# A change to a kernel

A Trainium2 kernel in raw Bass. Each change is traced through the code before it is run; then its result is given, and at the end why.

## The inputs

From the reference program:

~~~python
kernel_name = 'mk_cond_seq_d1_seqx_r2_45b632'
~~~

The reference program's inputs, by name, type and shape:

~~~text
x: float32 [2, 2048, 512]
cond_1024: float32 [2, 512]
L0_cond_Wqkv: float32 [512, 1536]
L0_cond_Wproj: float32 [512, 512]
L0_cond_bproj: float32 [512]
L0_cond_W1: float32 [512, 2048]
L0_cond_b1: float32 [2048]
L0_cond_W2: float32 [2048, 512]
L0_cond_b2: float32 [512]
L0_cond_g1: float32 [512]
L0_cond_be1: float32 [512]
L0_cond_g2: float32 [512]
L0_cond_be2: float32 [512]
L0_cond_Wada: float32 [512, 3072]
L0_cond_bada: float32 [3072]
~~~

## The kernel

This version passes the check below. Parts that the changes do not touch are left out, as marked.

~~~python
from contextlib import ExitStack
import concourse.bass as bass
from concourse import mybir
F32 = mybir.dt.float32
F32R = mybir.dt.float32r
BF16 = mybir.dt.bfloat16
ACT = mybir.ActivationFunctionType
ALU = mybir.AluOpType
AX = mybir.AxisListType
P = 128
BATCH, SEQ, D = 2, 2048, 512
HEADS, HD = 16, 32
HID = 4 * D
TOK = BATCH * SEQ
KT = D // P
HT = HID // P
CH = 512
NCH = TOK // CH
TT = CH // P
# ... lines 20 to 22 left out
QC = SEQ // CH
SCALE = float(HD) ** -0.5
EPS = 1e-5
# ... lines 26 to 28 left out
V_ROWS = 56
M_SHA, M_SCA, M_GTA, M_SHM, M_SCM, M_GTM = 0, 4, 8, 12, 16, 20
def raw(ap):
    return ap.bitcast(F32)
def terms(a_hi, a_lo, b_hi, b_lo):
    return ((a_hi, b_hi), (a_lo, b_hi), (a_hi, b_lo))
def await_count(eng, carrier, sem, value):
    eng.wait_ge(sem, value)
    eng.sem_inc(carrier, 1)
class Common:
    def __init__(self, nc, ctx):
        def sb(name, shape, dt=F32):
            return ctx.enter_context(nc.sbuf_tensor(name, shape, dt))
        def dram(name, shape):
            return nc.dram_tensor(name, shape, F32, kind="Internal").ap()
        self.ident = sb("ident", [P, P])
        self.mask_row = sb("mask_row", [P, CH], BF16)
        self.ones = sb("ones", [P, P])
        self.vcol = sb("vcol", [P, V_ROWS])
        self.cond_t = sb("cond_t", [P, KT, BATCH])
# ... lines 49 to 51 left out
        self.qk = dram("qk_scratch", (2, 2, D, TOK))
        self.v = dram("v_scratch", (TOK, D))
        self.m = dram("m_scratch", (QC, 2, GH * CH))
        self.o = dram("o_scratch", (NG, P, SEQ))
        self.x2 = dram("x2_scratch", (TOK, D))
        self.xm2 = dram("xm2_scratch", (D, TOK))
        self.gates = dram("gate_scratch", (2 * BATCH * KT, P))
        self.o_stored = [ctx.enter_context(nc.semaphore(f"b_o_stored{u}")) for u in range(2)]
        with ExitStack() as staged:
            self.xn = staged.enter_context(nc.sbuf_tensor("xn", [P, TT, D], F32))
            self.y32 = staged.enter_context(nc.sbuf_tensor("y32", [P, 2, CH], F32))
        self.gate = sb("gate", [P, 2, BATCH, D])
        self.gbias = sb("gbias", [P, BATCH, D])
class Early:
    MROW = GH * TT
    def __init__(self, nc, ctx):
        def sb(name, shape, dt=F32):
            return ctx.enter_context(nc.sbuf_tensor(name, shape, dt))
        def over(*parts):
            with ExitStack() as staged:
                return [staged.enter_context(nc.sbuf_tensor(name, shape, dt)) for name, shape, dt in parts]
# ... lines 73 to 79 stand in the diff
        at = over(*((n, [P, KT, D], F32) for n in ("under_p_hi0", "p_full0", "under_p_hi1", "p_full1", "under_o_hi0", "o_in0")))
        self.p_full, self.o_in = at[1:4:2], at[5]
        self.k_st = sb("k_st0", [P, GH, SEQ], F32R)
        self.qx_st = sb("qx_st", [P, 2, GH, CH], F32R)
        self.v_sb = sb("v_sb0", [P, KEYT, P])
        self.q_st = sb("q_st", [P, 2, GH, CH], F32R)
        self.part = sb("part", [P, 2, self.MROW, QC])
# ... lines 87 to 90 left out
class Sums:
    def __init__(self, plan, pooled):
        self.plan, self.pooled = plan, pooled
        self.adds, self.released, done = [], [], 0
        for s, (pos, kt) in enumerate(plan.steps):
# ... lines 96 to 105 left out
    def direct(self, s):
        pos, kt = self.plan.steps[s]
        return kt not in self.pooled[self.plan.order[pos]]
    def first_direct(self, s):
        pos, _ = self.plan.steps[s]
        return self.direct(s) and not any(self.direct(r) for r in range(s) if self.plan.steps[r][0] == pos)
    def first_add(self, s):
        pos, kt = self.plan.steps[s]
# ... lines 114 to 116 left out
class Plan:
    POOLED = {3: (0, 1, 2, 4, 5, 6, 8, 9, 10, 12), 2: (0, 1, 2, 4, 5, 6, 8, 9), 1: (0, 1, 2, 4), 0: ()}
    POOLED_LAST = {3: (0, 1, 2, 4, 5, 6, 8, 9, 10, 12), 2: (0, 1, 4, 7), 1: (), 0: ()}
    def __init__(self):
        self.order = list(range(QC))[::-1]
        self.steps = [(pos, kt) for pos, c in enumerate(self.order) for kt in range((c + 1) * TT)]
# ... lines 123 to 135 left out
        self.sums = {True: Sums(self, self.POOLED), False: Sums(self, self.POOLED_LAST)}
# ... lines 137 to 142 left out
        span, total, spent, at, passed = sum(weight.values()), sum(price), 0, 0, 0
        self.items, self.items_at = [], {b: [] for b in weight}
# ... lines 145 to 160 left out
        first = [i for d, i in self.items_at[1] if not d]
# ... lines 162 to 164 left out
        at = 0
        for b in range(2, self.NB + 2):
            until = len(rest) * min(b - 1, LAST - 1) // (LAST - 1)
            found = rest[at:until]
            at = until
# ... lines 170 to 189 left out
    def norm(self, it):
        return not isinstance(it, int) and it[0] == "norm"
    def diagonal(self, s):
        pos, kt = self.steps[s]
        return kt >= self.order[pos] * TT
    def mid(self, s):
        pos, kt = self.steps[s]
# ... lines 197 to 203 left out
    def queue(self, more):
        return self.items if more else self.tail
    def own_until(self):
        return max(b for b, found in self.tail_at.items() for _, i in found if not self.norm(self.tail[i]))
    def group(self, g, it):
        return g + (1 if not isinstance(it, int) and it[0] == 0 else 0)
    def through(self, pos, more=True):
# ... lines 211 to 214 left out
def newton_rstd(nc, dve, link, ve, sd, r, t):
    link(nc.vector.reciprocal(r, sd))
    link(nc.vector.tensor_tensor(t, r, r, ALU.mult))
    link(nc.vector.tensor_tensor(t, t, ve, ALU.mult))
    link(nc.vector.tensor_scalar(t, t, -0.5, 1.5, ALU.mult, ALU.add))
    link(nc.vector.tensor_tensor(r, r, t, ALU.mult))
def phase_qkv(nc, K, E, L, x, cond, wada, bada, vecs, wqkv):
    with ExitStack() as ctx:
        def sb(name, shape, dt=F32):
            return ctx.enter_context(nc.sbuf_tensor(name, shape, dt))
        def pb(name, shape):
# ... lines 226 to 235 stand in the diff
        vrow = sb("vrow", [V_ROWS, P])
        xm_hi = sb("xm_hi", [P, 2, KT, CH], F32R)
# ... lines 238 to 246 stand in the diff
        ve = sb("ve", [P, TT])
        sd = sb("sd", [P, TT])
        rstd = sb("rstd", [P, TT])
        tmp = sb("tmp", [P, TT])
        one_sc = sb("one_sc", [P, BATCH, KT])
        tp = [pb(f"tp{i}", [P, CH]) for i in range(2)]
        acc = [pb(f"acc{i}", [P, CH]) for i in range(4)]
        misc = pb("misc", [P, CH])
# ... lines 255 to 266 stand in the diff
        x_free = sem("a_x_free")
        var_ready = sem("a_var_ready")
        sd_ready = sem("a_sd_ready")
        xn_ready = sem("a_xn_ready")
        tp_ready = sem("a_tp_ready")
        tp_free = sem("a_tp_free")
        xm_ready = sem("a_xm_ready")
        acc_ready = sem("a_acc_ready")
        acc_free = sem("a_acc_free")
# ... lines 276 to 280 left out
        chain = sem("a_dve_chain")
        k_loaded = [sem(f"a_k_loaded{kc}") for kc in range(QC)]
        qx_loaded = [sem(f"a_qx_loaded{u}") for u in range(2)]
        q_loaded = sem("a_q_loaded")
        mod_loaded = sem("a_mod_loaded")
        mod_summed = sem("a_mod_summed")
# ... lines 287 to 293 left out
        held = sem("a_wait_carrier")
        held_dve = sem("a_dve_wait_carrier")
        block = ctx.enter_context(nc.Block())
        def part(w):
            return slice(w * D, (w + 1) * D)
        count = {}
        for n in (4, 5, 6):
# ... lines 301 to 306 stand in the diff
            return [(i // (KT * BATCH), i // BATCH % KT, i % BATCH) for i in range(4 * j, 4 * j + 4)]
        def opened(n, j):
            start = sum(c for at, c in count.items() if at < (n, j))
            return list(range(start, min(start + count[n, j], len(L.opening)) if (n, j) in count else len(L.opening) if n == NCH else start))
        def bank(i):
            return i % 2 if i < WIDE else (i - WIDE) % 4
        def values(n):
            return xs[:, 1, :, :] if n == NCH - 1 else st_v[:, :, :]
        def last_user(i):
# ... lines 316 to 334 stand in the diff
                    sp.dma_start(raw(dst[row * HD:(row + 1) * HD, pos, :, :]),
                                 K.qk[0, hl, 0:P, L.order[pos] * CH:(L.order[pos] + 1) * CH]
                                 .rearrange("(h r) n -> r h n", r=HD)).then_inc(loaded, 16)
            def load_k(kc):
                cols = slice(kc * CH, (kc + 1) * CH)
                for row, hl in enumerate((0, 1, 0)):
                    sp.dma_start(raw(E.k_st[row * HD:(row + 1) * HD, :, cols]),
                                 K.qk[1, hl, 0:P, cols].rearrange("(h r) n -> r h n", r=HD)).then_inc(k_loaded[kc], 16)
            for n in range(2, NCH):
                if n == NCH - 1:
                    sp.wait_ge(qk_stored[0], 32 * (QC + 1))
                    load_queries(0, E.qx_st, qx_loaded[0])
                sp.wait_ge(x_free, n - 1)
                load_x(n, n % 2)
# ... lines 349 to 355 stand in the diff
                if n == QC + 1:
                    sp.wait_ge(small_pe, 4)
                    sp.wait_ge(qk_stored[1], 32 * 2)
                    load_k(0)
                if n > QC:
                    sp.wait_ge(qk_stored[1], 32 * (n - QC + 2))
                    load_k(n - QC)
            load_queries(1, E.qx_st, qx_loaded[1])
            sp.wait_ge(small_dve, 4)
# ... lines 365 to 371 left out
            for hl, t in enumerate((E.m_hi, E.m_lo)):
                sp.dma_start(K.m[0, hl, :].rearrange("(r n) -> r n", n=P), raw(t[:, 0, :])).then_inc(m_stored, 16)
            sp.wait_ge(m_stored, 32)
            sp.dma_start(raw(E.q_st[3 * HD:3 * HD + 2, 0, :, :]),
# ... lines 376 to 379 left out
        def _(pool):
            nc.gpsimd.memset(K.ident[:, :], 0.0).then_inc(c_ready, 1)
            nc.gpsimd.memset(K.mask_row[:, :], 0.0).then_inc(c_ready, 1)
            nc.gpsimd.memset(K.ones[:, :], 1.0).then_inc(c_ready, 1)
            pool.wait_ge(c_ready, 3)
            nc.gpsimd.affine_select(out=K.ident[:, :], in_=K.ident[:, :], compare_op=ALU.not_equal, fill=1.0, base=0,
# ... lines 386 to 420 stand in the diff
            def body(n, u, more):
                if more:
                    std(n + 1)
                for j in range(2 * KT):
                    if j % KT == 0:
                        act.wait_ge(qk_stored[j // KT], 32 * (n + 1))
                    act.wait_ge(acc_ready, NT * n + j + 1 + 1)
                    nc.scalar.activation(st_hi[:, j // KT, j % KT, :], acc[j % 4][:, :], ACT.Copy).then_inc(hi_ready, 1)
# ... lines 429 to 434 left out
            def store_qk(n, half):
                act.wait_ge(acc_free, NT * n + KT * (half + 1) + 4)
                for part, st in enumerate((st_hi, st_lo)):
                    act.dma_start(K.qk[half, part, :, n * CH:(n + 1) * CH].rearrange("(t p) n -> p t n", p=P),
                                  raw(st[:, half, :, :])).then_inc(qk_stored[half], 16)
            for half in range(2):
                act.sem_inc(qk_stored[half], 32)
            act.sem_inc(v_stored, 16)
# ... lines 443 to 446 left out
        def _(dve):
            links = [0]
            def link(ins):
                links[0] += 1
                ins.then_inc(first_chain, 1)
                dve.wait_ge(first_chain, links[0])
# ... lines 453 to 483 stand in the diff
                                            ALU.subtract, ALU.mult).then_inc(xn_ready, 1)
                dve.wait_ge(xn_ready, TT * (n + 1))
                dve.sem_inc(x_free, 1)
            def modulate(n, u, t):
                b = n // (NCH // BATCH)
                dve.wait_ge(tp_ready, n * KT + t + 1 + 1)
                nc.vector.tensor_scalar(y32[:, t % 2, :], tp[t % 2][:, :], aff(b, 0, t), aff(b, 1, t),
                                        ALU.mult, ALU.add).then_inc(tp_free, 1)
                dve.wait_ge(tp_free, n * KT + t + 1 + 2)
                nc.vector.tensor_copy(xm_hi[:, u, t, :], y32[:, t % 2, :]).then_inc(xm_ready, 1)
                dve.wait_ge(xm_ready, 2 * (n * KT + t) + 1)
                nc.vector.tensor_tensor(xm_lo[:, u, t, :], y32[:, t % 2, :], raw(xm_hi[:, u, t, :]),
                                        ALU.subtract).then_inc(xm_ready, 1)
            def aff(b, which, t):
                return K.aff1[:, b, which, t:t + 1]
            def late_modulation():
                dve.wait_ge(small_pe, 4)
                ps = misc[:, 0:2 * (M1 - M0) * BATCH].rearrange("p (m b r) -> p b m r", b=BATCH, r=2)
                for b in range(BATCH):
                    link(nc.vector.tensor_tensor(K.mod[:, b, M0:M1], ps[:, b, :, 0], K.vcol[:, V_BADA + M0:V_BADA + M1], ALU.add))
                    link(nc.vector.tensor_scalar(one_sc[:, b, :], K.mod[:, b, M_SCM:M_SCM + KT], 1.0, None, ALU.add))
                    link(nc.vector.tensor_tensor(K.aff2[:, b, 0, :], one_sc[:, b, :], K.vcol[:, V_G2:V_G2 + KT], ALU.mult))
                    link(nc.vector.tensor_tensor(K.aff2[:, b, 1, :], one_sc[:, b, :], K.vcol[:, V_BE2:V_BE2 + KT], ALU.mult))
                    link(nc.vector.tensor_tensor(K.aff2[:, b, 1, :], K.aff2[:, b, 1, :], K.mod[:, b, M_SHM:M_SHM + KT], ALU.add))
# ... lines 508 to 529 stand in the diff
                                                raw(st_hi[:, j // KT, j % KT, :]), ALU.subtract).then_inc(acc_free, 1)
                    else:
                        dve.wait_ge(acc_ready, NT * n + j + 1 + 1)
                        if j == 2 * KT:
                            dve.wait_ge(v_stored, 16 * (n + 1))
                        ins = nc.vector.tensor_copy(values(n)[:, j - 2 * KT, :], acc[j % 4][:, :])
                        ins.then_inc(acc_free, 1)
                dve.wait_ge(acc_free, NT * (n + 1) + 4)
                dve.sem_inc(v_ready, 1)
            def item(i):
# ... lines 540 to 543 left out
                most = E.part[:, pos, h * TT + t, kc:kc + 1]
                if kc == L.order[pos]:
                    await_count(dve, held_dve, mx_ready, i + 1)
                    nc.vector.tensor_tensor_reduce(unused[:, bank(i), 0:w], src[:, 0:w], K.mask_row[:, CH - w:], 1.0, LOWEST,
                                                   ALU.add, ALU.max, most).then_inc(mx_free, 1)
# ... lines 549 to 551 left out
                if i == len(L.batch[0]) - 1:
                    dve.wait_ge(mx_free, i + 1)
                    nc.vector.tensor_reduce(E.mcol[:, 0, :], E.part[:, 0, :, :], AX.X, ALU.max).then_inc(mcol_ready, 1)
            def turned(i, m):
                dve.wait_ge(mx_ready, i + 1)
                nc.vector.tensor_scalar(E.m_hi[:, 0, :], m, -1.0, None, ALU.mult).then_inc(m_ready, 1)
                dve.wait_ge(m_ready, 1)
                nc.vector.scalar_tensor_tensor(out=E.m_lo[:, 0, :], in0=m, scalar=-1.0, in1=raw(E.m_hi[:, 0, :]),
                                               op0=ALU.mult, op1=ALU.subtract).then_inc(m_ready, 1)
                dve.wait_ge(m_ready, 2)
                dve.sem_inc(mx_free, 1)
# ... lines 563 to 605 stand in the diff
                    pe.wait_ge(xn_ready, TT * (n + 1))
# ... lines 607 to 620 stand in the diff
                            ops = terms(w_hi[:, t, cols], w_lo[:, t, cols], xm_hi[:, u, t, :], xm_lo[:, u, t, :])
                        else:
                            cols = slice((j - 2 * KT) * P, (j - 2 * KT + 1) * P)
                            ops = terms(xm_hi[:, u, t, cols], xm_lo[:, u, t, cols], w_hi[:, t, 2 * D:], w_lo[:, t, 2 * D:])
                        for k, (a, b) in enumerate(ops):
                            ins = nc.tensor.matmul(acc[j % 4][:, :], a, b, start=(t == 0 and k == 0),
                                                   stop=(t == KT - 1 and k == 2))
                        if t == KT - 1:
                            ins.then_inc(acc_ready, 1)
                        for i in opened(n, j)[t:t + 1]:
# ... lines 631 to 645 stand in the diff
            def item(i):
                it, out = L.opening[i], mx[bank(i)]
                if last_user(i) >= 0:
                    pe.wait_ge(mx_free, last_user(i) + 1)
                if i == 0:
                    pe.wait_ge(small_dve, 4)
                if i == WIDE:
                    pe.wait_ge(tp_free, KT * NCH + 2)
                if isinstance(it, int):
                    pe.wait_ge(mcol_ready, 1)
                    nc.tensor.transpose(out[0:E.MROW, 0:P], E.mcol[:, 0, :], K.ident[:, :]).then_inc(mx_ready, 1)
                    return
                pos, h, t, kc, w = it
                if i in (0, len(L.batch[0])):
                    pe.wait_ge(qx_loaded[pos], 48)
                if pos == 0 and h == t == 0:
# ... lines 662 to 668 stand in the diff
                item(i)
def phase_attention(nc, K, E, L, wproj, bproj):
    ROWS, MROWS = 3 * HD, 3 * HD + 2
    BUF = 5
    RING = 3
    SQ = 32
    PREPARE = L.own_until() + 1
    with ExitStack() as ctx:
        def sb(name, shape, dt=F32):
            return ctx.enter_context(nc.sbuf_tensor(name, shape, dt))
        def pb(name, shape):
            return ctx.enter_context(nc.psum_tensor(name, shape, F32))
        def sem(name):
            return ctx.enter_context(nc.semaphore(name))
# ... lines 683 to 693 left out
        part, mcol, m_hi, m_lo = E.part, E.mcol, E.m_hi, E.m_lo
# ... lines 695 to 699 left out
        k_loaded = [[sem(f"b_k_loaded{u}{kc}") for kc in range(QC)] for u in range(2)]
        v_loaded = [sem(f"b_v_loaded{u}") for u in range(2)]
# ... lines 702 to 730 left out
        held = sem("b_wait_carrier")
# ... lines 732 to 748 left out
        def ready_count(g, n, more=True):
# ... lines 750 to 759 left out
        def _(sp):
            def place(g):
                return g // (HEADS // GH), g % (HEADS // GH)
            def load_k(g, u, kc):
                b, gg = place(g)
                cols = slice(kc * CH, (kc + 1) * CH)
# ... lines 766 to 777 left out
            def load_v(g, u):
                b, gg = place(g)
                sp.dma_start(v_sb[u][:, :, :],
                             K.v[bass.ds(b * SEQ, SEQ), bass.ds(gg * P, P)].rearrange("(t p) d -> p t d", p=P)).then_inc(v_loaded[u], 16)
# ... lines 782 to 784 left out
            def store_m_load_q(g, pos):
                load_queries(g, pos, q_st, q_loaded)
                await_count(sp, held, m_ready, 2 * (QC * g + pos + 1))
                for hl, t in enumerate((m_hi, m_lo)):
                    sp.dma_start(K.m[pos, hl, :].rearrange("(r n) -> r n", n=P), raw(t[:, pos % 2, :])).then_inc(m_stored, 16)
# ... lines 790 to 863 left out
        def _(pool):
# ... lines 865 to 873 left out
            def add(g, s, more):
# ... lines 875 to 944 left out
        def _(dve):
# ... lines 946 to 965 left out
            def turn(g, ready, pos, bank):
                n = QC * g + pos
                dve.wait_ge(mx_ready, ready + 1)
                dve.wait_ge(m_stored, 32 * n + 32)
                m = bank[0:E.MROW, 0:P]
                nc.vector.tensor_scalar(m_hi[:, pos % 2, :], m, -1.0, None, ALU.mult).then_inc(m_ready, 1)
                dve.wait_ge(m_ready, 2 * n + 1)
                nc.vector.scalar_tensor_tensor(out=m_lo[:, pos % 2, :], in0=m, scalar=-1.0, in1=raw(m_hi[:, pos % 2, :]),
                                               op0=ALU.mult, op1=ALU.subtract).then_inc(m_ready, 1)
                dve.wait_ge(m_ready, 2 * n + 2)
                dve.sem_inc(mx_free, 1)
# ... lines 977 to 1013 left out
            def gate_weights():
                dve.wait_ge(gates_loaded, 16 * (1 + BATCH))
                dve.wait_ge(p_loaded, 16)
                for b in range(BATCH):
                    for t in range(KT):
                        ins = nc.vector.tensor_tensor(E.p_full[b][:, t, :], E.p_raw[:, t, :], K.gate[:, 0, b, :], ALU.mult)
# ... lines 1020 to 1027 left out
        def _(pe):
# ... lines 1029 to 1061 left out
            def product(g, u, s, more):
# ... lines 1063 to 1072 left out
                for h in range(GH):
                    rows = slice(h * HD, (h + 1) * HD)
                    ins = nc.tensor.matmul(o_ps[rows, m:], v_sb[u][:, kt, rows], prob[:, s % BUF, h, m:],
                                           start=(kt == 0), stop=end)
                if L.sums[more].direct(s):
# ... lines 1078 to 1080 left out
                    for h in range(GH):
                        ins = nc.tensor.matmul(r_ps[h * HD:(h + 1) * HD, m:], K.ones[:, 0:HD], prob[:, s % BUF, h, m:],
# ... lines 1083 to 1086 left out
            def total(g, s, pos, more):
# ... lines 1088 to 1093 left out
                for h in range(GH):
                    ins = nc.tensor.matmul(r_ps[h * HD:(h + 1) * HD, :], K.ones[:, 0:HD], psum_k[:, pos % 2, h, :],
# ... lines 1096 to 1116 left out
def phase_project(nc, K, E, x):
    with ExitStack() as ctx:
        def sb(name, shape, dt=F32):
            return ctx.enter_context(nc.sbuf_tensor(name, shape, dt))
        def pb(name, shape):
            return ctx.enter_context(nc.psum_tensor(name, shape, F32))
        def sem(name):
            return ctx.enter_context(nc.semaphore(name))
# ... lines 1125 to 1132 left out
        xs = sb("p_xs", [P, 2, TT, D])
        xn = sb("p_xn", [P, TT, D])
        y = sb("p_y", [P, 2, KT, CH])
        bst = sb("p_bst", [P, TT, 6])
        mv = sb("p_mv", [P, TT, 2])
        ve = sb("p_ve", [P, TT])
        sd = sb("p_sd", [P, TT])
        rstd = sb("p_rstd", [P, TT])
        tmp = sb("p_tmp", [P, TT])
        tp = [pb(f"p_tp{i}", [P, CH]) for i in range(2)]
        acc = [pb(f"p_acc{i}", [P, D]) for i in range(TT)]
        chain = sem("p_dve_chain")
        o_loaded = [sem(f"p_o_loaded{u}") for u in range(OB)]
        x_loaded = [sem(f"p_x_loaded{u}") for u in range(2)]
# ... lines 1147 to 1149 left out
        acc_ready = sem("p_acc_ready")
        x2_ready = sem("p_x2_ready")
        x2_stored = [sem(f"p_x2_stored{u}") for u in range(2)]
        var_ready = sem("p_var_ready")
        sd_ready = sem("p_sd_ready")
        xn_ready = sem("p_xn_ready")
        tp_ready = sem("p_tp_ready")
# ... lines 1157 to 1162 left out
        def _(sp):
            def load_o(n):
# ... lines 1165 to 1168 left out
                cols = slice((n % (NCH // BATCH)) * CH, (n % (NCH // BATCH) + 1) * CH)
                sp.dma_start(o_in[n % OB][:, :, :], K.o[b * KT:(b + 1) * KT, :, cols].rearrange("g p n -> p g n")).then_inc(o_loaded[n % OB], 16)
            def load_x(n):
                sp.dma_start(xs[:, n % 2, :, :], x[n * CH:(n + 1) * CH, :].rearrange("(t p) d -> p t d", p=P)).then_inc(x_loaded[n % 2], 16)
# ... lines 1173 to 1234 left out
        def _(dve):
            links = [0]
            def link(ins):
                links[0] += 1
                ins.then_inc(chain, 1)
                dve.wait_ge(chain, links[0])
# ... lines 1241 to 1245 left out
            def norm(n):
                for t in range(TT):
                    dve.wait_ge(x2_ready, TT * n + t + 1)
                    ins = nc.vector.bn_stats(bst[:, t, :], xs[:, n % 2, t, :])
                link(ins)
                for t in range(TT):
                    ins = nc.vector.bn_aggr(mv[:, t, :], bst[:, t, :])
                link(ins)
                nc.vector.tensor_scalar(ve[:, :], mv[:, :, 1], EPS, None, ALU.add).then_inc(var_ready, 1)
                dve.wait_ge(sd_ready, n + 1)
                newton_rstd(nc, dve, link, ve[:, :], sd[:, :], rstd[:, :], tmp[:, :])
                for t in range(TT):
                    nc.vector.tensor_scalar(xn[:, t, :], xs[:, n % 2, t, :], mv[:, t, 0:1], rstd[:, t:t + 1],
                                            ALU.subtract, ALU.mult).then_inc(xn_ready, 1)
            def modulate(n):
                if n >= 2:
                    dve.wait_ge(y_stored[n % 2], 16 * (n // 2))
                for t in range(KT):
                    dve.wait_ge(tp_ready, n * KT + t + 1)
                    nc.vector.tensor_scalar(y[:, n % 2, t, :], tp[t % 2][:, :], K.aff2[:, batch(n), 0, t:t + 1],
                                            K.aff2[:, batch(n), 1, t:t + 1], ALU.mult, ALU.add).then_inc(y_ready, 1)
# ... lines 1267 to 1276 left out
        def _(pe):
            def project(n, s):
# ... lines 1279 to 1281 left out
                cols = slice(s * P, (s + 1) * P)
                b = batch(n)
                for t in range(KT):
                    for k, (a, c) in enumerate(terms(o_hi[n % OB][:, t, cols], o_lo[n % OB][:, t, cols], E.p_hi[b][:, t, :], E.p_lo[b][:, t, :])):
                        ins = nc.tensor.matmul(acc[s][:, :], a, c, start=(t == 0 and k == 0), stop=(t == KT - 1 and k == 2))
                ins.then_inc(acc_ready, 1)
            def turn(n, t):
                pe.wait_ge(y_ready, n * KT + t + 1)
                if t == 0:
                    pe.wait_ge(xn_ready, TT * (n + 1))
                for s in range(TT):
                    ins = nc.tensor.transpose(tp[t % 2][:, s * P:(s + 1) * P], xn[:, s, t * P:(t + 1) * P], K.ident[:, :])
                ins.then_inc(tp_ready, 1)
# ... lines 1295 to 1303 left out
def phase_mlp(nc, K, w1, w2, b2, out):
    with ExitStack() as ctx:
        def sb(name, shape, dt=F32):
            return ctx.enter_context(nc.sbuf_tensor(name, shape, dt))
        def pb(name, shape):
            return ctx.enter_context(nc.psum_tensor(name, shape, F32))
        def sem(name):
            return ctx.enter_context(nc.semaphore(name))
# ... lines 1312 to 1324 left out
        xm_hi = sb("m_xm_hi", [P, KT, CH], F32R)
        xm_lo = sb("m_xm_lo", [P, KT, CH], F32R)
        xs = sb("m_xs", [P, TT, D])
# ... lines 1328 to 1332 left out
        acc = [pb(f"m_acc{i}", [P, D]) for i in range(TT)]
        b_loaded = sem("m_b_loaded")
        w_loaded = [sem(f"m_w_loaded{u}") for u in range(2)]
        w_hi_ready = sem("m_w_hi_ready")
        w_split = sem("m_w_split")
# ... lines 1338 to 1344 left out
        x_loaded = sem("m_x_loaded")
# ... lines 1346 to 1350 left out
        acc_ready = sem("m_acc_ready")
        acc_free = sem("m_acc_free")
        out_ready = sem("m_out_ready")
        out_stored = sem("m_out_stored")
        held = sem("m_wait_carrier")
# ... lines 1356 to 1362 left out
        def _(sp):
# ... lines 1364 to 1370 left out
            def load_x(n):
                sp.dma_start(xs[:, :, :], K.x2[bass.ds(n * CH, CH), :].rearrange("(t p) d -> p t d", p=P)).then_inc(x_loaded, 16)
# ... lines 1373 to 1486 left out
        def _(pe):
# ... lines 1488 to 1491 left out
            def multiply(n, j):
# ... lines 1493 to 1495 left out
                for s in range(TT):
                    if j == 0:
                        pe.wait_ge(acc_free, TT * n + s + 1)
                    cols = slice(s * P, (s + 1) * P)
# ... lines 1500 to 1526 left out
def build(nc, x, cond, wqkv, wproj, bproj, w1, b1, w2, b2, g1, be1, g2, be2, wada, bada, out, phases="abcd"):
    x = x.rearrange("b t d -> (b t) d")
    out = out.rearrange("b t d -> (b t) d")
    vecs = [(V_BADA, bada), (V_G1, g1), (V_BE1, be1), (V_G2, g2), (V_BE2, be2), (V_B1, b1)]
    with ExitStack() as ctx:
        K = Common(nc, ctx)
        with ExitStack() as early:
            E, L = Early(nc, early), Plan()
# ... lines 1535 to 1562 left out
~~~

## The check

Each version is built for the chip and then run in the instruction-level simulator with its race detector on. The run must end, and the outputs must be finite and agree with the reference within bounds. A version can fail by a data race, a semaphore race, a deadlock, NaN or inf, wrong values, a read of memory that it has not written, or a refusal by the build. The simulator fills memory that was never written with NaN and refuses most reads of bytes that still belong to an earlier tile.

## Change 1, to the kernel above

~~~diff
--- before.py
+++ after.py
@@ -73,7 +73,7 @@
         self.w_raw, self.ada, _, self.st_v, self.xs = over(
             ("w_raw", [P, KT, 3 * D], F32), ("ada", [P, KT, 2 * D], F32), ("rest_of_qx", [P, 4 * CH], F32),
             ("st_v", [P, TT, D], F32), ("xs", [P, 2, TT, D], F32))
-        self.mod_raw, self.mod_first = over(("mod_raw", [P, KT, KT, D], F32), ("mod_first", [P, KT, D], F32))
+        self.mod_raw, self.mod_acc = over(("mod_raw", [P, KT, KT, D], F32), ("mod_acc", [P, KT, BATCH, D], F32))
         at = over(*((f"{n}{b}", [P, KT, D], F32R) for b in range(BATCH) for n in ("p_hi", "p_lo")),
                   ("o_hi0", [P, KT, CH], F32R), ("o_lo0", [P, KT, CH], F32R), ("p_raw", [P, KT, D], F32))
         self.p_hi, self.p_lo, self.o_hi, self.o_lo, self.p_raw = at[0:4:2], at[1:4:2], at[4], at[5], at[6]
@@ -226,10 +226,9 @@
             return ctx.enter_context(nc.psum_tensor(name, shape, F32))
         def sem(name):
             return ctx.enter_context(nc.semaphore(name))
-        AHEAD = 5
         NT = 3 * D // P
         w_raw, ada, xs, xn, y32, st_v = E.w_raw, E.ada, E.xs, K.xn, K.y32, E.st_v
-        mod_raw, mod_first = E.mod_raw, E.mod_first
+        mod_raw, mod_acc = E.mod_raw, E.mod_acc
         M0, M1 = M_GTA, M_GTM + KT
         w_hi = sb("w_hi", [P, KT, 3 * D], F32R)
         w_lo = sb("w_lo", [P, KT, 3 * D], F32R)
@@ -238,9 +237,10 @@
         xm_lo = sb("xm_lo", [P, 2, KT, CH], F32R)
         st_hi = sb("st_hi", [P, 2, KT, CH], F32R)
         st_lo = sb("st_lo", [P, 2, KT, CH], F32R)
+        silu = sb("silu", [P, 2, KT * BATCH])
         gcol = sb("gcol", [P, 2, BATCH, KT])
         grow = sb("grow", [2 * BATCH * KT, P])
-        cnd = st_v[0:BATCH, 0:3, :]
+        cnd = st_v[0:BATCH, 0, :]
         unused = sb("a_unused", [P, 4, CH], BF16)
         bst = sb("bst", [P, TT, 6])
         mv = sb("mv", [P, TT, 2])
@@ -255,12 +255,13 @@
         mx = [misc, pb("a_mx", [P, CH])] + tp
         c_ready = sem("a_constants_ready")
         v_loaded = sem("a_vectors_loaded")
-        ada_loaded = sem("a_ada_loaded")
+        cond_loaded = sem("a_cond_loaded")
+        ada_loaded = [sem(f"a_ada_loaded{n}") for n in range(2)]
+        first_hi = sem("a_first_hi_ready")
         w_loaded = [sem(f"a_w_loaded_{n}") for n in "qkv"]
         w_hi_ready = sem("a_w_hi_ready")
         w_split = [sem(f"a_w_split_{n}") for n in "qkv"]
         silu_e = sem("a_silu_exp_ready")
-        silu_r = sem("a_silu_ready")
         small_pe = sem("a_small_pe")
         small_dve = sem("a_small_dve")
         x_loaded = [sem(f"a_x_loaded{u}") for u in range(2)]
@@ -301,6 +302,13 @@
             count.update({(n, j): 1 if 5 <= j < 9 else 3 for j in range(6 if n == 4 else 3, NT)})
         count.update({(7, j): 4 for j in range(1, NT)})
         WIDE = sum(c for (n, _), c in count.items() if n < 7)
+        def ahead(n):
+            return 5 if n else 7
+        sums = {(n, j): 3 for n in (1, 2) for j in (3, 4, 9, 10, 11)}
+        sums[2, 11] = 5
+        def summed(n, j):
+            start = sum(c for at, c in sums.items() if at < (n, j))
+            return range(start, start + sums.get((n, j), 0))
         def modulated(n, j):
             if n != 3 or j >= 2 * KT:
                 return []
@@ -316,19 +324,23 @@
             return max((k for k in range(i) if bank(k) == bank(i)), default=-1)
         @block.sync
         def _(sp):
-            sp.dma_start(cnd[:, 0, :], cond).then_inc(v_loaded, 16)
+            def load_ada(n):
+                cols = slice(n * D, (n + 1) * D)
+                sp.dma_start(ada[:, :, cols], wada[:, cols].rearrange("(t p) n -> p t n", p=P)).then_inc(ada_loaded[n], 16)
+            def load_w(w):
+                sp.dma_start(w_raw[:, :, part(w)], wqkv[:, part(w)].rearrange("(t p) n -> p t n", p=P)).then_inc(w_loaded[w], 16)
+            def load_x(n, u):
+                sp.dma_start(xs[:, u, :, :], x[n * CH:(n + 1) * CH, :].rearrange("(t p) d -> p t d", p=P)).then_inc(x_loaded[u], 16)
+            sp.dma_start(cnd, cond).then_inc(cond_loaded, 16)
+            load_ada(0)
+            load_w(0)
+            load_x(0, 0)
             for at, v in vecs:
                 n = v.shape[0] // P
                 sp.dma_start(vrow[at:at + n, :], v.rearrange("(t p) -> t p", p=P)).then_inc(v_loaded, 16)
-            sp.dma_start(ada[:, :, :], wada[:, 0:2 * D].rearrange("(t p) n -> p t n", p=P)).then_inc(ada_loaded, 16)
-            def load_x(n, u):
-                sp.dma_start(xs[:, u, :, :], x[n * CH:(n + 1) * CH, :].rearrange("(t p) d -> p t d", p=P)).then_inc(x_loaded[u], 16)
-            load_x(0, 0)
-            sp.wait_ge(ada_loaded, 16)
-            for w in range(3):
-                if w == 1:
-                    sp.wait_ge(w_loaded[0], 16)
-                sp.dma_start(w_raw[:, :, part(w)], wqkv[:, part(w)].rearrange("(t p) n -> p t n", p=P)).then_inc(w_loaded[w], 16)
+            load_ada(1)
+            load_w(1)
+            load_w(2)
             load_x(1, 1)
             def load_queries(pos, dst, loaded):
                 for row, hl in enumerate((0, 0, 1)):
@@ -349,7 +361,7 @@
                 if n == 2:
                     sp.wait_ge(small_pe, 3)
                     for w in range(3):
-                        sp.wait_ge(w_split[w], 1)
+                        sp.wait_ge(w_split[w], KT if w else 1)
                     for m in range(KT):
                         cols = slice(M0 * P + m * D, M0 * P + (m + 1) * D)
                         sp.dma_start(mod_raw[:, m, :, :], wada[:, cols].rearrange("(t p) n -> p t n", p=P)).then_inc(mod_loaded, 16)
@@ -386,35 +398,28 @@
                                     pattern=[[-1, P]], channel_multiplier=1).then_inc(c_ready, 1)
             nc.gpsimd.affine_select(out=K.mask_row[:, CH - P:], in_=K.mask_row[:, CH - P:], compare_op=ALU.is_ge, fill=NEG,
                                     base=0, pattern=[[-1, P]], channel_multiplier=1).then_inc(c_ready, 1)
-            pool.wait_ge(w_hi_ready, 2)
-            nc.gpsimd.tensor_tensor(w_lo[:, :, part(1)], w_raw[:, :, part(1)], raw(w_hi[:, :, part(1)]), ALU.subtract).then_inc(w_split[1], 1)
-            pool.wait_ge(w_split[1], 1)
-            pool.wait_ge(mod_loaded, 16 * KT)
-            steps = [0]
-            def step(ins):
-                steps[0] += 1
-                ins.then_inc(mod_summed, 1)
-                pool.wait_ge(mod_summed, steps[0])
-            for m in range(KT):
-                w, first = mod_raw[:, m, :, :], mod_first[:, :, :]
-                c = [K.cond_t[:, :, b:b + 1].broadcast_to([P, KT, D]) for b in range(BATCH)]
-                step(nc.gpsimd.tensor_tensor(first, w, c[0], ALU.mult))
-                step(nc.gpsimd.tensor_tensor(w, w, c[1], ALU.mult))
-                for t in (first, w):
-                    step(nc.gpsimd.tensor_tensor(t[:, 0:2, :], t[:, 0:2, :], t[:, 2:4, :], ALU.add))
-                step(nc.gpsimd.tensor_tensor(w[:, 0, :], w[:, 0, :], w[:, 1, :], ALU.add))
-                step(nc.gpsimd.tensor_tensor(w[:, 1, :], first[:, 0, :], first[:, 1, :], ALU.add))
+            pool.wait_ge(w_hi_ready, 3)
+            pool.wait_ge(tp_free, 1 + 2)
+            for w in (1, 2):
+                for t in range(KT):
+                    nc.gpsimd.tensor_tensor(w_lo[:, t, part(w)], w_raw[:, t, part(w)], raw(w_hi[:, t, part(w)]), ALU.subtract).then_inc(w_split[w], 1)
             pool.wait_ge(small_pe, 4)
             nc.gpsimd.memset(raw(E.k_st[3 * HD:3 * HD + 2, :, :]), 1.0).then_inc(c_ready, 1)
         @block.scalar
         def _(act):
-            act.wait_ge(v_loaded, 16 * (1 + len(vecs)))
-            nc.scalar.activation(cnd[:, 1, :], cnd[:, 0, :], ACT.Exp, scale=-1.0).then_inc(silu_e, 1)
+            def w_high(w):
+                act.wait_ge(w_loaded[w], 16)
+                nc.scalar.activation(w_hi[:, :, part(w)], w_raw[:, :, part(w)], ACT.Copy).then_inc(w_hi_ready, 1)
+            act.wait_ge(small_pe, 1)
+            nc.scalar.activation(silu[:, 0, :], acc[3][:, 0:KT * BATCH], ACT.Exp, scale=-1.0).then_inc(silu_e, 1)
+            w_high(0)
             act.wait_ge(var_ready, 1)
             nc.scalar.activation(sd[:, :], ve[:, :], ACT.Sqrt).then_inc(sd_ready, 1)
-            for w in range(3):
-                act.wait_ge(w_loaded[w], 16)
-                nc.scalar.activation(w_hi[:, :, part(w)], w_raw[:, :, part(w)], ACT.Copy).then_inc(w_hi_ready, 1)
+            for w in (1, 2):
+                w_high(w)
+            for t in range(KT):
+                act.wait_ge(tp_free, t + 1 + 2)
+                nc.scalar.activation(xm_hi[:, 0, t, :], y32[:, t % 2, :], ACT.Copy).then_inc(first_hi, 1)
             def std(n):
                 act.wait_ge(var_ready, n + 1)
                 nc.scalar.activation(sd[:, :], ve[:, :], ACT.Sqrt).then_inc(sd_ready, 1)
@@ -453,31 +458,32 @@
             dve.sem_inc(tp_free, 2)
             dve.sem_inc(acc_free, 4)
             dve.wait_ge(silu_e, 1)
-            link(nc.vector.tensor_scalar(cnd[:, 2, :], cnd[:, 1, :], 1.0, None, ALU.add))
-            link(nc.vector.reciprocal(cnd[:, 1, :], cnd[:, 2, :]))
-            nc.vector.tensor_tensor(cnd[:, 2, :], cnd[:, 1, :], cnd[:, 0, :], ALU.mult).then_inc(silu_r, 1)
-            dve.wait_ge(small_pe, 1)
-            nc.vector.tensor_copy(K.vcol[:, :], misc[:, 0:V_ROWS]).then_inc(small_dve, 1)
+            link(nc.vector.tensor_scalar(silu[:, 0, :], silu[:, 0, :], 1.0, None, ALU.add))
+            link(nc.vector.reciprocal(silu[:, 1, :], silu[:, 0, :]))
+            nc.vector.tensor_tensor(K.cond_t[:, :, :].rearrange("p t b -> p (t b)"), acc[3][:, 0:KT * BATCH],
+                                    silu[:, 1, :], ALU.mult).then_inc(small_dve, 1)
             dve.wait_ge(small_pe, 2)
-            nc.vector.tensor_copy(K.cond_t[:, :, :], misc[:, 64:64 + KT * BATCH].rearrange("p (t b) -> p t b", b=BATCH)).then_inc(small_dve, 1)
+            nc.vector.tensor_copy(K.vcol[:, :], acc[2][:, 0:V_ROWS]).then_inc(small_dve, 1)
             CHAINS = 7
+            def lk(n, k, ins):
+                ins.then_inc(chain, 1)
+                dve.wait_ge(chain, n * CHAINS + k)
+            def statistics(n, u):
+                dve.wait_ge(x_loaded[u], (n // 2) * 16 + 16)
+                for t in range(TT):
+                    ins = nc.vector.bn_stats(bst[:, t, :], xs[:, u, t, :])
+                lk(n, 1, ins)
+                for t in range(TT):
+                    ins = nc.vector.bn_aggr(mv[:, t, :], bst[:, t, :])
+                lk(n, 2, ins)
+                nc.vector.tensor_scalar(ve[:, :], mv[:, :, 1], EPS, None, ALU.add).then_inc(var_ready, 1)
             def norm(n, u):
-                at = [0]
-                def lk(ins):
+                at = [2]
+                def link_next(ins):
                     at[0] += 1
-                    ins.then_inc(chain, 1)
-                    dve.wait_ge(chain, n * CHAINS + at[0])
-                dve.wait_ge(x_loaded[u], (n // 2) * 16 + 16)
-                for t in range(TT - 1):
-                    nc.vector.bn_stats(bst[:, t, :], xs[:, u, t, :])
-                lk(nc.vector.bn_stats(bst[:, TT - 1, :], xs[:, u, TT - 1, :]))
-                dve.sem_inc(held, 1)
-                for t in range(TT - 1):
-                    nc.vector.bn_aggr(mv[:, t, :], bst[:, t, :])
-                lk(nc.vector.bn_aggr(mv[:, TT - 1, :], bst[:, TT - 1, :]))
-                nc.vector.tensor_scalar(ve[:, :], mv[:, :, 1], EPS, None, ALU.add).then_inc(var_ready, 1)
+                    lk(n, at[0], ins)
                 dve.wait_ge(sd_ready, n + 1)
-                newton_rstd(nc, dve, lk, ve[:, :], sd[:, :], rstd[:, :], tmp[:, :])
+                newton_rstd(nc, dve, link_next, ve[:, :], sd[:, :], rstd[:, :], tmp[:, :])
                 dve.wait_ge(tp_ready, n * KT + 1)
                 for t in range(TT):
                     nc.vector.tensor_scalar(xn[:, t, :], xs[:, u, t, :], mv[:, t, 0:1], rstd[:, t:t + 1],
@@ -508,22 +514,38 @@
                 for which, m in enumerate((M_GTA, M_GTM)):
                     link(nc.vector.tensor_copy(gcol[:, which, :, :], K.mod[:, :, m:m + KT]))
                 dve.sem_inc(small_dve, 1)
+            def modulation_sum(i):
+                m, t, b = i // (KT * BATCH), i // BATCH % KT, i % BATCH
+                acc_of, w, c = mod_acc[:, m, b, :], mod_raw[:, m, t, :], K.cond_t[:, t, b:b + 1]
+                if i == 0:
+                    dve.wait_ge(mod_loaded, 16 * KT)
+                if t == 0:
+                    nc.vector.tensor_scalar(acc_of, w, c, None, ALU.mult).then_inc(mod_summed, 1)
+                else:
+                    dve.wait_ge(mod_summed, i - BATCH + 1)
+                    nc.vector.scalar_tensor_tensor(out=acc_of, in0=w, scalar=c, in1=acc_of, op0=ALU.mult, op1=ALU.add).then_inc(mod_summed, 1)
             def gate_rows():
                 dve.wait_ge(small_pe, 5)
                 nc.vector.tensor_copy(grow[:, :], misc[0:2 * BATCH * KT, 0:P]).then_inc(small_dve, 1)
             def body(n, u, more):
                 if more:
-                    norm(n + 1, 1 - u)
+                    statistics(n + 1, 1 - u)
+                    if n:
+                        norm(n + 1, 1 - u)
                     dve.wait_ge(acc_ready, NT * n + 1)
                 for j in range(NT):
+                    if (n, j) == (0, KT):
+                        norm(1, 1)
                     if (n, j) == (QC, 0):
                         late_modulation()
-                    if (n, j) == (QC, 3):
+                    if (n, j) == (QC, 5):
                         gate_rows()
+                    for i in summed(n, j):
+                        modulation_sum(i)
                     for i in opened(n, j):
                         item(i)
-                    if more and 0 <= j - AHEAD < KT:
-                        modulate(n + 1, 1 - u, j - AHEAD)
+                    if more and 0 <= j - ahead(n) < KT:
+                        modulate(n + 1, 1 - u, j - ahead(n))
                     if j < 2 * KT:
                         dve.wait_ge(hi_ready, 2 * KT * n + j + 1)
                         nc.vector.tensor_tensor(st_lo[:, j // KT, j % KT, :], acc[j % 4][:, :],
@@ -563,43 +585,54 @@
             def w_low(w):
                 dve.wait_ge(w_hi_ready, w + 1)
                 nc.vector.tensor_tensor(w_lo[:, :, part(w)], w_raw[:, :, part(w)], raw(w_hi[:, :, part(w)]), ALU.subtract).then_inc(w_split[w], 1)
-            norm(0, 0)
-            w_low(0)
-            dve.wait_ge(small_dve, 1)
-            dve.wait_ge(small_pe, 3)
-            mod_ps = misc[:, 128:128 + 8 * BATCH].rearrange("p (m b) -> p b m", b=BATCH)
-            for b in range(BATCH):
+            def columns(b):
+                mod_ps = misc[:, 128:128 + 8 * BATCH].rearrange("p (m b) -> p b m", b=BATCH)
                 link(nc.vector.tensor_tensor(K.mod[:, b, 0:8], mod_ps[:, b, :], K.vcol[:, V_BADA:V_BADA + 8], ALU.add))
                 link(nc.vector.tensor_scalar(one_sc[:, b, :], K.mod[:, b, M_SCA:M_SCA + KT], 1.0, None, ALU.add))
                 link(nc.vector.tensor_tensor(K.aff1[:, b, 0, :], one_sc[:, b, :], K.vcol[:, V_G1:V_G1 + KT], ALU.mult))
                 link(nc.vector.tensor_tensor(K.aff1[:, b, 1, :], one_sc[:, b, :], K.vcol[:, V_BE1:V_BE1 + KT], ALU.mult))
                 link(nc.vector.tensor_tensor(K.aff1[:, b, 1, :], K.aff1[:, b, 1, :], K.mod[:, b, M_SHA:M_SHA + KT], ALU.add))
+            def first_y(t):
+                dve.wait_ge(tp_ready, t + 1 + 1)
+                nc.vector.tensor_scalar(y32[:, t % 2, :], tp[t % 2][:, :], aff(0, 0, t), aff(0, 1, t),
+                                        ALU.mult, ALU.add).then_inc(tp_free, 1)
+            def first_low(t):
+                dve.wait_ge(first_hi, t + 1)
+                nc.vector.tensor_tensor(xm_lo[:, 0, t, :], y32[:, t % 2, :], raw(xm_hi[:, 0, t, :]), ALU.subtract).then_inc(xm_ready, 2)
+            w_low(0)
+            statistics(0, 0)
+            norm(0, 0)
+            dve.wait_ge(small_dve, 2)
+            dve.wait_ge(small_pe, 3)
+            columns(0)
+            first_y(0)
             for t in range(KT):
-                modulate(0, 0, t)
-            w_low(2)
+                if t + 1 < KT:
+                    first_y(t + 1)
+                first_low(t)
+            columns(1)
             all_chunks(body)
             for i in opened(NCH, 0):
                 item(i)
         @block.tensor
         def _(pe):
             pe.wait_ge(c_ready, 5)
-            pe.wait_ge(v_loaded, 16 * (1 + len(vecs)))
-            nc.tensor.transpose(misc[:, 0:V_ROWS], vrow[:, :], K.ident[0:V_ROWS, 0:V_ROWS]).then_inc(small_pe, 1)
-            pe.wait_ge(silu_r, 1)
+            pe.sem_inc(tp_ready, 1)
+            pe.sem_inc(acc_ready, 1)
+            pe.wait_ge(cond_loaded, 16)
+            for t in range(KT):
+                ins = nc.tensor.transpose(acc[3][:, t * BATCH:(t + 1) * BATCH], cnd[:, t * P:(t + 1) * P], K.ident[0:BATCH, 0:BATCH])
+            ins.then_inc(small_pe, 1)
+            pe.wait_ge(v_loaded, 16 * len(vecs))
+            nc.tensor.transpose(acc[2][:, 0:V_ROWS], vrow[:, :], K.ident[0:V_ROWS, 0:V_ROWS]).then_inc(small_pe, 1)
             pe.wait_ge(small_dve, 1)
-            for t in range(KT):
-                ins = nc.tensor.transpose(misc[:, 64 + t * BATCH:64 + (t + 1) * BATCH], cnd[:, 2, t * P:(t + 1) * P],
-                                          K.ident[0:BATCH, 0:BATCH])
-            ins.then_inc(small_pe, 1)
-            pe.wait_ge(small_dve, 2)
-            pe.wait_ge(ada_loaded, 16)
             for m in range(8):
+                if m % KT == 0:
+                    pe.wait_ge(ada_loaded[m // KT], 16)
                 for t in range(KT):
                     ins = nc.tensor.matmul(misc[:, 128 + m * BATCH:128 + (m + 1) * BATCH], ada[:, t, m * P:(m + 1) * P],
                                            K.cond_t[:, t, :], start=(t == 0), stop=(t == KT - 1))
             ins.then_inc(small_pe, 1)
-            pe.sem_inc(tp_ready, 1)
-            pe.sem_inc(acc_ready, 1)
             def turn(n, t):
                 pe.wait_ge(tp_free, n * KT + t + 1)
                 if t == 0:
@@ -607,14 +640,29 @@
                 for s in range(TT):
                     ins = nc.tensor.transpose(tp[t % 2][:, s * P:(s + 1) * P], xn[:, s, t * P:(t + 1) * P], K.ident[:, :])
                 ins.then_inc(tp_ready, 1)
+            def first_tiles():
+                pe.wait_ge(acc_free, KT)
+                pe.wait_ge(w_split[0], 1)
+                for t in range(KT):
+                    pe.wait_ge(xm_ready, 2 * (t + 1))
+                    for j in range(KT):
+                        cols = slice(j * P, (j + 1) * P)
+                        for k, (a, b) in enumerate(terms(w_hi[:, t, cols], w_lo[:, t, cols], xm_hi[:, 0, t, :], xm_lo[:, 0, t, :])):
+                            ins = nc.tensor.matmul(acc[j][:, :], a, b, start=(t == 0 and k == 0), stop=(t == KT - 1 and k == 2))
+                        if t == KT - 1:
+                            ins.then_inc(acc_ready, 1)
+                    if t + 2 < KT:
+                        turn(0, t + 2)
             def body(n, u, more):
+                if n == 0:
+                    first_tiles()
                 pe.wait_ge(xm_ready, 2 * KT * (n + 1))
-                for j in range(NT):
-                    if more and 0 <= j - AHEAD < KT:
-                        turn(n + 1, j - AHEAD)
+                for j in range(0 if n else KT, NT):
+                    if more and 0 <= j - ahead(n) < KT:
+                        turn(n + 1, j - ahead(n))
                     pe.wait_ge(acc_free, NT * n + j + 1)
                     if j % KT == 0:
-                        pe.wait_ge(w_split[j // KT], 1)
+                        pe.wait_ge(w_split[j // KT], KT if j >= KT else 1)
                     for t in range(KT):
                         if j < 2 * KT:
                             cols = slice(j * P, (j + 1) * P)
@@ -631,15 +679,15 @@
                             item(i)
                         for at in modulated(n, j)[t:t + 1]:
                             modulation(*at)
-                    if (n, j) == (QC, 1):
+                    if (n, j) == (QC, 3):
                         pe.wait_ge(small_dve, 3)
                         nc.tensor.transpose(misc[0:2 * BATCH * KT, 0:P], gcol[:, :, :, :].rearrange("p w b t -> p (w b t)"),
                                             K.ident[:, :]).then_inc(small_pe, 1)
             def modulation(m, part_of, b):
                 if m == part_of == b == 0:
-                    pe.wait_ge(mod_summed, 6 * KT)
+                    pe.wait_ge(mod_summed, KT * KT * BATCH)
                 at = 2 * ((m * KT + part_of) * BATCH + b)
-                ins = nc.tensor.matmul(misc[:, at:at + 2], mod_raw[:, m, 1 - b, part_of * P:(part_of + 1) * P], K.ones[:, 0:2],
+                ins = nc.tensor.matmul(misc[:, at:at + 2], mod_acc[:, m, b, part_of * P:(part_of + 1) * P], K.ones[:, 0:2],
                                        start=True, stop=True)
                 if at == 2 * ((M1 - M0) * BATCH - 1):
                     ins.then_inc(small_pe, 1)
@@ -662,7 +710,7 @@
                     pe.wait_ge(k_loaded[kc], 48)
                 nc.tensor.matmul(out[:, 0:w], E.qx_st[0:3 * HD, pos, h, t * P:(t + 1) * P],
                                  E.k_st[0:3 * HD, h, kc * CH:kc * CH + w], start=True, stop=True).then_inc(mx_ready, 1)
-            for t in range(KT):
+            for t in range(2):
                 turn(0, t)
             all_chunks(body)
             for i in opened(NCH, 0):
~~~

### Trace

1. Hunks in order.
 - Early: `mod_first` [P,KT,D] becomes `mod_acc` [P,KT,BATCH,D] in the overlay behind `mod_raw`.
 - phase_qkv buffers: new `silu`; `cnd` shrinks to `st_v[0:BATCH, 0, :]`.
 - Semaphores: `cond_loaded`, two `ada_loaded` and `first_hi` are added; `silu_r` is removed.
 - Schedule: `ahead(n)` is 7 for chunk 0 and 5 after; a `sums` table is added.
 - SP: loads are reordered, and `w_split[w]` is awaited at KT for w=1,2.
 - Pool: modulation sums go; it makes `w_lo` for k and v, tile by tile.
 - ACT: Exp from `acc[3]`, `w_high`, and `xm_hi[:,0,t]` for chunk 0.
 - DVE: silu, `statistics`/`norm` split, `modulation_sum`, `columns`, `first_y`, `first_low`; `gate_rows` moves to j=5.
 - PE: transposes into `acc[3]` and `acc[2]`, `first_tiles`, gate transpose at j=3, only two opening turns.

2. Overlay bytes. `w_raw` takes 24 KiB (0-24), `ada` 24-40, `rest_of_qx` 40-48, `st_v` 48-56, `xs` 56-72. `mod_raw` is 32 KiB, and `mod_acc` is 4*2*512*4 = 16 KiB, so 32-48. It stops exactly where `st_v` starts, so live `st_v` and `xs` are untouched. `silu` adds 64 bytes per partition; the total cannot be formed from the printed lines and the growth is tiny.

3. Does anything still use 32-48 when `mod_acc` is first written? Sum 0 waits `mod_loaded` at 64. SP issues those DMAs after `small_pe` 3 (PE has read all of `ada`) and `w_split` 1/4/4. Those counts need every reader of `w_raw`: DVE's one op, Pool's eight, and ACT's copies before them. Four Pool increments make 4, so that wait covers every core's share. `rest_of_qx` is bound to `_`. Closed.

4. Does `qx_st`, which covers 32-48, get loaded while PE still reads `mod_acc`? `load_queries(0, ...)` waits `qk_stored[0]` at 160, which chunk 3's first half already gives while modulation runs to j=7. That alone would not order it. SP however passes `sp.wait_ge(small_pe, 4)` at n=5, before n=7, and `small_pe` 4 comes from the last modulation matmul. That line closes it, and `load_k(0)` over `mod_raw` as well.

5. Startup. PE puts four transposes into `acc[3]`, `small_pe` 1; then vrow into `acc[2]`, `small_pe` 2. ACT reads `acc[3]` after 1. DVE waits `silu_e`, links the add and reciprocal, and multiplies `acc[3]` by `silu[:, 1, :]`: one PSUM input, `small_dve` 1. Column t*BATCH+b matches `"p t b -> p (t b)"`. The `acc[2]` copy gives 2. PE waits `small_dve` 1 for the matmuls into `misc`. Each of the pairs uses different banks, so no collision. The vectors number six, and `v_loaded` is 16*6 without cond. `vrow` has 24+16+16 = 56 rows written.

6. `acc_free` is 4 from the start, so can `first_tiles` overwrite `acc[2]` or `acc[3]` before DVE has read them? PE also waits `xm_ready` 2, from `first_low(0)`, which sits behind `dve.wait_ge(small_dve, 2)`. Both reads are complete by then, and ACT's is behind `silu_e`. Closed.

7. Chunk 0 by hand. `tp_ready` starts at 1, `tp_free` at 2.
 - `norm(0)` waits `tp_ready` 1; turns 0 and 1 need `tp_free` 1 and 2 and `xn_ready` 4, giving `tp_ready` 3.
 - `first_y(0)` waits 2, `tp_free` 3; ACT waits 3 and writes `xm_hi`.
 - `first_y(1)` waits 3, `tp_free` 4; `first_low(0)` waits `first_hi` 1, `xm_ready` 2.
 - PE t=0, then turn 2 needs `tp_free` 3, `tp_ready` 4; `first_y(2)` waits 4.
 - Turn 3 needs 4, `tp_ready` 5; `first_y(3)` waits 5, leaving `tp_free` 6 and finally `xm_ready` 8.
 ACT's earlier work needs only DMAs and `var_ready` 1, which DVE gives before `first_y`. No cycle.

8. Does `first_y(2)` overwrite `y32[:, 0, :]` under `first_low(0)` or ACT? DVE waited `first_hi` 1. Its `tp_ready` 4 comes from a turn that PE issues after waiting `xm_ready` 2, so `first_low(0)` has completed. The same holds one trip on with `xm_ready` 4.

9. `first_tiles` leaves four groups open, but in four banks, each with its own start at t=0,k=0; `first_mm` clears only its own bank. The transposes go to `tp`. `acc_ready` becomes 5, and consumers of j wait j+2. Then PE runs j=4..11; j=4 waits `acc_free` 5.

10. Is there a cycle around `norm(1, 1)` at (0,4)? It needs `sd_ready` 2, from ACT's `std(1)` at the start of its body 0, on `var_ready` 2 from `statistics(1)`, issued before. `tp_ready` 5 is already there. PE's turn(1,0) at j=7 waits `xn_ready` 8 and `tp_free` 5; j=4..7 need `acc_free` 5..8, from DVE j=0..3, all before that norm or before its own wait. `modulate(1,1,0)` waits `tp_ready` 6, `tp_free` 7, `xm_ready` 9: counts agree. Turn(1,2) at j=9 needs 7, met at DVE j=7. The last turn falls at j=10 < 12.

11. Statistics split: `lk` counts 1, 2, then newton 3..7 = CHAINS. `ve` read in newton is behind `sd_ready`, which ACT gives after `var_ready`. `mv` is rewritten only after `xn_ready` of the previous norm. The removed `held` increment only carried a wait; `lk`'s own `dve.wait_ge` before `bn_aggr` still orders it.

12. Sums: 10 entries of 3, the last raised to 5, give 32. (1,3) takes 0-2; (2,11) starts at 27 and ends at 31. For i=2 the wait is `mod_summed` 1, so sum 0 is done; for i=31, 30, so sum 29. t=0 entries write fresh columns. PE waits 32 in chunk 3, and DVE reaches 32 within chunk 2. `mod_loaded` does not depend on chunk 1, so DVE is not stuck at (1,3). The products over t followed by the ones matmul give the right column sum.

13. `columns(1)` reads `misc` late, but PE next writes `misc` in chunk 3 after `mod_summed` 32, later on DVE. `aff1` for b=1 is first used for chunk 4. Gate path: DVE (4,0) gives `small_dve` 3, PE transposes after j=3, `small_pe` 5, DVE copies at j=5, and item 0 (from j=6) waits `small_dve` 4.

14. `w_split` waits on PE: 1 for q, KT for k and v; Pool needs `w_hi_ready` 3 and `tp_free` 3, both without PE's j=4. `cnd` inside `st_v` is read before `small_pe` 1, which precedes DVE's first values write.

15. Weighing: no fault was found. The riskiest access is the `qx_st` load over `mod_acc`, closed by `sp.wait_ge(small_pe, 4)` at n=5; next the early reuse of `acc[2]`/`acc[3]`, closed by `pe.wait_ge(xm_ready, 2 * (t + 1))`. Hidden uses of the removed names remain a small risk. The forecast is a pass.

Verdict before the run: it passes the check (chance of passing: 88 in 100).

### Result

The version passed the check. It also gave the right result on a Trainium2 chip.

## Why change 1 passed

A near version failed with a data race:

~~~text
PsumBankConflict: PSUM bank conflict (core 0): PE WRITE(misc) and the earlier Activation READ(misc) both use PSUM bank 6, partitions 0-31, and nothing orders them: the earlier instruction is Activation instruction #1 and engine PE is only synchronized with Activation instructions through #0.
Prior Instruction I-153 : ACT Activation wait:S[a_small_pe]>=1 out=[dt.float32@silu_set:[[16, 128], [1, 8]]] in=[dt.float32@misc_set+64:[[512, 128], [1, 8]], 0, -1, 0] func=ActivationFunctionType.Exp  update:S[a_silu_exp_ready]++1
[cut]
~~~

From that version to this one (the hunks that bear on the fault; one other is left out):

~~~diff
--- before.py
+++ after.py
@@ -412,5 +412,5 @@
                 nc.scalar.activation(w_hi[:, :, part(w)], w_raw[:, :, part(w)], ACT.Copy).then_inc(w_hi_ready, 1)
             act.wait_ge(small_pe, 1)
-            nc.scalar.activation(silu[:, 0, :], misc[:, 64:64 + KT * BATCH], ACT.Exp, scale=-1.0).then_inc(silu_e, 1)
+            nc.scalar.activation(silu[:, 0, :], acc[3][:, 0:KT * BATCH], ACT.Exp, scale=-1.0).then_inc(silu_e, 1)
             w_high(0)
             act.wait_ge(var_ready, 1)
@@ -461,8 +461,8 @@
             link(nc.vector.tensor_scalar(silu[:, 0, :], silu[:, 0, :], 1.0, None, ALU.add))
             link(nc.vector.reciprocal(silu[:, 1, :], silu[:, 0, :]))
-            nc.vector.tensor_tensor(K.cond_t[:, :, :].rearrange("p t b -> p (t b)"), misc[:, 64:64 + KT * BATCH],
+            nc.vector.tensor_tensor(K.cond_t[:, :, :].rearrange("p t b -> p (t b)"), acc[3][:, 0:KT * BATCH],
                                     silu[:, 1, :], ALU.mult).then_inc(small_dve, 1)
             dve.wait_ge(small_pe, 2)
-            nc.vector.tensor_copy(K.vcol[:, :], misc[:, 0:V_ROWS]).then_inc(small_dve, 1)
+            nc.vector.tensor_copy(K.vcol[:, :], acc[2][:, 0:V_ROWS]).then_inc(small_dve, 1)
             CHAINS = 7
             def lk(n, k, ins):
@@ -622,8 +622,8 @@
             pe.wait_ge(cond_loaded, 16)
             for t in range(KT):
-                ins = nc.tensor.transpose(misc[:, 64 + t * BATCH:64 + (t + 1) * BATCH], cnd[:, t * P:(t + 1) * P], K.ident[0:BATCH, 0:BATCH])
+                ins = nc.tensor.transpose(acc[3][:, t * BATCH:(t + 1) * BATCH], cnd[:, t * P:(t + 1) * P], K.ident[0:BATCH, 0:BATCH])
             ins.then_inc(small_pe, 1)
             pe.wait_ge(v_loaded, 16 * len(vecs))
-            nc.tensor.transpose(misc[:, 0:V_ROWS], vrow[:, :], K.ident[0:V_ROWS, 0:V_ROWS]).then_inc(small_pe, 1)
+            nc.tensor.transpose(acc[2][:, 0:V_ROWS], vrow[:, :], K.ident[0:V_ROWS, 0:V_ROWS]).then_inc(small_pe, 1)
             pe.wait_ge(small_dve, 1)
             for m in range(8):
~~~

The most fragile place is the startup PSUM traffic. PE puts the cond transposes into `acc[3]` and raises `small_pe` to 1, which releases the ACT Exp. PE then waits only `pe.wait_ge(v_loaded, 16 * len(vecs))` before the vrow transpose, which nothing orders after the Exp.

`nc.tensor.transpose(acc[2][:, 0:V_ROWS], ...)` keeps this safe: `acc[2]` and `acc[3]` are separate PSUM tensors in separate banks. The next PE writes, into `misc`, follow `pe.wait_ge(small_dve, 1)`. DVE gives that after `silu_e`, so the Exp is finished, and the vcol copy still in flight reads `acc[2]`. `pe.wait_ge(xm_ready, 2 * (t + 1))` holds off the first chunk's reuse of `acc[2]` and `acc[3]`.

The near version put both transposes in `misc`, columns 64 to 71 and 0 to 55. Its message pairs a PE write of `misc` with the Exp read in bank 6, partitions 0-31. The write is the vrow transpose: the cond transposes come before `small_pe` 1, which the Exp awaits, and the matmuls follow `small_dve` 1, which DVE gives after `silu_e`. The rule, in the message and the Trainium skill's PSUM page, is bank by quadrant, so disjoint columns do not help. Its vcol copy from `misc` would also have been unordered with the matmuls (not run).

The earlier passing kernel ran Exp on SBUF `cnd`, so ACT did not read `misc` there.

The trace in hindsight. Step 5 decided it: `acc[3]`, `acc[2]` and `misc` are kept apart, though it does not name the exposed pair, the vrow write beside the Exp read. The near version's message shows that this pair mattered more than the `qx_st` load that step 15 ranked first.

Step 7 is false in "ACT's earlier work needs only DMAs and `var_ready` 1": ACT also executes `act.wait_ge(small_pe, 1)`. PE meets that wait early, so no cycle follows. The other counts hold on recount: 32 sums, 7 chain links, `tp_free` 6 and `xm_ready` 8 after chunk 0.

The pass settles the doubt about hidden uses of removed names. Two points rest on lines that are not printed: the byte range of `qx_st` in step 4 uses `GH`, and the order of the chunk bodies comes from `all_chunks`. The passing run contradicts neither.

To carry over. When a startup operand moves from SBUF into PSUM and gains a new reading engine, check every later PE write to that bank, at any columns, for a wait that covers the new reader, or confirm that the write uses another bank.
